# A change to a kernel

A Trainium2 kernel in Tile for eight cores. Each change is traced through the code before it is run; then its result is given, and at the end why.

## The inputs

From the reference program:

~~~python
kernel_name = 'mk_conv_preact_d2_conv_nchw1024_ae31a1'
~~~

The reference program's inputs, by name, type and shape, before any split over the cores:

~~~text
x: bfloat16 [128, 1024, 14, 14]
L1_conv_w1: bfloat16 [256, 1024, 1, 1]
L1_conv_w2: bfloat16 [256, 256, 3, 3]
L1_conv_w3: bfloat16 [1024, 256, 1, 1]
L1_conv_g1: bfloat16 [256]
L1_conv_b1: bfloat16 [256]
L1_conv_m1: bfloat16 [256]
L1_conv_v1: bfloat16 [256]
L1_conv_g2: bfloat16 [256]
L1_conv_b2: bfloat16 [256]
L1_conv_m2: bfloat16 [256]
L1_conv_v2: bfloat16 [256]
L1_conv_g3: bfloat16 [1024]
L1_conv_b3: bfloat16 [1024]
L1_conv_m3: bfloat16 [1024]
L1_conv_v3: bfloat16 [1024]
~~~

## The kernel

This version passes the check below.

~~~python
import concourse.tile as tile
from concourse import mybir, bass
from concourse.libnrt import (PhysicalAddress, get_dma_mask_from_physical,
                              logical_to_physical_core_id)
from concourse.masks import make_identity
ENG = mybir.EngineType
POOL = ENG.Pool
GROUPS = [list(range(8))]
BF, F32 = mybir.dt.bfloat16, mybir.dt.float32
ACT = mybir.ActivationFunctionType
ALU = mybir.AluOpType
S = 196
F = 8 * S
EPS = 1e-5
N_ROOT = 2
N_PEER = (128 - N_ROOT) // 7
REST = N_PEER - N_ROOT
PERIOD = 7.1
SINGLES = 6
FILL_UNTIL = 60.0
X_BUFS = 6
SLOTS = 5
NEAR, FAR = (1, 2, 3), (4, 5, 6, 7)
def input_shard_spec():
    return {}
def route(arm):
    rank = arm.logical % 8
    me = int(arm) % 128
    root = logical_to_physical_core_id(arm.logical - rank, arm.node_id_4)
    pa = PhysicalAddress.from_phys(root, node_id=arm.node_id_4)
    mask = 0 if rank == 0 else get_dma_mask_from_physical(me, root)
    return rank, mask, {"pid": pa.pnc, "routing_id": pa.rid}
def leaves(arm):
    me = int(arm) % 128
    to = []
    for r in range(1, 8):
        phys = logical_to_physical_core_id(arm.logical + r, arm.node_id_4)
        pa = PhysicalAddress.from_phys(phys, node_id=arm.node_id_4)
        mask = get_dma_mask_from_physical(me, phys)
        to.append((mask & -mask, {"pid": pa.pnc, "routing_id": pa.rid}))
    return to
def image_of(rank, n):
    return N_ROOT * rank + n if n < N_ROOT else REST * rank + 8 * N_ROOT - REST - N_ROOT + n
class Plan:
    SAME, CROSS = 0.125, 0.2
    def __init__(self):
        self.steps = []
        self.by_name = {}
    def add(self, name, engine, time, due, run, after=(), ready=0.0, lag=0.0, urgent=False):
        step = dict(name=name, engine=engine, time=time, due=due, run=run, ready=ready, lag=lag, urgent=urgent,
                    after=[a for a in after if a is not None], start=None)
        self.steps.append(step)
        self.by_name[name] = step
        return name
    def order(self, filler=None):
        by_name = self.by_name
        for step in self.steps:
            step["after"] = [by_name[a] for a in step["after"] if a in by_name]
        waiting = list(self.steps)
        free, done = {}, []
        def can_start(step):
            t = step["ready"]
            for a in step["after"]:
                if a["start"] is None:
                    return None
                t = max(t, a["start"] + a["time"] + a["lag"] + (self.SAME if a["engine"] == step["engine"] else self.CROSS))
            return t
        while waiting:
            best = None
            options = {}
            for step in waiting:
                r = can_start(step)
                if r is not None:
                    options.setdefault(step["engine"], []).append((max(r, free.get(step["engine"], 0.0)), step))
            for engine, found in options.items():
                now = min(t for t, _ in found)
                t, step = min(((t, o) for t, o in found if t <= now + 1e-9), key=lambda c: c[1]["due"])
                for t2, o in found:
                    if o["urgent"] and o["due"] < step["due"] and t2 < t + step["time"] - 0.12 and t2 - t < 0.5:
                        fits = [c for c in found if c[0] + c[1]["time"] <= t2 + 0.1]
                        t, step = min(fits, key=lambda c: (c[1]["due"])) if fits else (t2, o)
                        break
                if best is None or t < best[0]:
                    best = t, step
            t, step = best
            step["start"] = t
            free[step["engine"]] = t + step["time"]
            waiting.remove(step)
            done.append(step)
        done.sort(key=lambda o: o["start"])
        out, pe = [], None
        for step in done:
            if step["engine"] == "PE":
                if filler and pe is not None:
                    gap = step["start"] - pe
                    time, last, run = filler
                    if step["start"] < last:
                        out += [run] * max(0, int((gap - 0.15) / time))
                pe = step["start"] + step["time"]
            out.append(step["run"])
        return out
def kernel(tc, ins, outs):
    nc = tc.nc
    v, act, pe = nc.vector, nc.scalar, nc.tensor
    xv = ins["x"].rearrange("n (p k) h w -> n p (k h w)", k=8)
    ov = outs[0].rearrange("n (p k) h w -> n p (k h w)", k=8)
    w1, w2, w3 = (ins[f"L1_conv_w{i}"] for i in (1, 2, 3))
    from contextlib import ExitStack
    with ExitStack() as es:
        es.enter_context(tc.manual_schedule(engines={ENG.PE, ENG.Activation, ENG.DVE, ENG.SP}))
        const = es.enter_context(tc.sbuf_pool(name="const", bufs=1))
        work = es.enter_context(tc.sbuf_pool(name="work", bufs=2))
        small = es.enter_context(tc.sbuf_pool(name="small", bufs=3))
        psum = es.enter_context(tc.psum_pool(name="psum", bufs=2))
        pid = nc.sync.partition_id()
        bases = nc.sync.snap(pid * N_ROOT), nc.sync.snap(pid * REST)
        near = [const.tile([128, 3, F], BF, name=f"near{b}") for b in range(SLOTS)]
        far = [const.tile([128, 4, F], BF, name=f"far{b}") for b in range(SLOTS)]
        w1n = const.tile([128, 2, 1024], BF, name="w1n")
        w2n = const.tile([128, 2, 256 * 9], BF, name="w2n")
        w3n = const.tile([128, 8, 256], BF, name="w3n")
        xb = [const.tile([128, F], BF, name=f"x{b}")[:] for b in range(X_BUFS - 2)]
        xb += [w[:].rearrange("p a b -> p (a b)")[:, :F] for w in (w1n, w3n)]
        xt = {}
        def load(n):
            xt[n] = xb[n % X_BUFS]
            return dict(out=xt[n], in_=xv[bass.ds(image_of(0, n) + bases[n >= N_ROOT], 1)].rearrange("n p f -> p (n f)"))
        ident = const.tile([128, 128], BF, name="ident")
        make_identity(nc, ident[:])
        warm = const.tile([128, 1], F32, name="warm")
        eps = const.tile([128, 1], F32, name="eps")
        v.memset(eps[:], EPS)
        raw = const.tile([128, 4, 12], BF, name="raw")
        w1v = w1.rearrange("(p j) c h w -> p j (c h w)", j=2)
        w2v = w2.rearrange("(p j) i h w -> p j (i h w)", j=2)
        act.dma_start(out=w1n[:, 0], in_=w1v[:, 0])
        act.activation(out=warm[:], in_=eps[:], func=ACT.Sqrt)
        nc.sync.dma_start(**load(0))
        nc.sync.dma_start(out=w1n[:, 1], in_=w1v[:, 1])
        for j in range(2):
            nc.sync.dma_start(out=w2n[:, j], in_=w2v[:, j])
        nc.sync.dma_start(**load(1))
        nc.sync.dma_start(out=w3n[:], in_=w3.rearrange("(p k) i h w -> p k (i h w)", k=8))
        g4 = const.tile([128, 128], F32, name="g4")
        nc.gpsimd.memset(g4[:], 0.25)
        nc.gpsimd.affine_select(out=g4[:].rearrange("p (g f) -> p g f", f=4), in_=g4[:].rearrange("p (g f) -> p g f", f=4),
                                pattern=[[-4, 32], [0, 4]], compare_op=ALU.is_ge, fill=0.0, base=0, channel_multiplier=1)
        nc.gpsimd.affine_select(out=g4[:].rearrange("p (g f) -> p g f", f=4), in_=g4[:].rearrange("p (g f) -> p g f", f=4),
                                pattern=[[4, 32], [0, 4]], compare_op=ALU.is_ge, fill=0.0, base=3, channel_multiplier=-1)
        for i, k0, k in ((1, 0, 2), (2, 2, 2), (3, 4, 8)):
            for a, c in enumerate("vgmb"):
                (nc.sync if i == 3 else nc.gpsimd).dma_start(out=raw[:, a, k0:k0 + k],
                                                             in_=ins[f"L1_conv_{c}{i}"].rearrange("(p k) -> p k", k=k))
        nc.sync.dma_start(**load(2))
        nc.sync.dma_start(**load(3))
        pads = [const.tile([128, 2, 16, 16], BF, name=f"pad{b}") for b in range(3)]
        for p in pads:
            nc.gpsimd.memset(p[:], 0.0)
        inv_all = const.tile([128, 12], F32, name="inv_all")
        sh_all = const.tile([128, 12], F32, name="sh_all")
        inv3b = const.tile([128, 8, S], BF, name="inv3b")
        inv = {1: inv_all[:, 0:2], 2: inv_all[:, 2:4], 3: inv_all[:, 4:12]}
        sh = {1: sh_all[:, 0:2], 2: sh_all[:, 2:4], 3: sh_all[:, 4:12]}
        sd12 = const.tile([128, 12], F32, name="sd12")
        def batch_norms():
            return [
                lambda: act.activation(out=sd12[:], in_=raw[:, 0], func=ACT.Sqrt, bias=eps[:]),
                lambda: v.reciprocal(out=sd12[:], in_=sd12[:]),
                lambda: v.tensor_tensor(out=inv_all[:], in0=sd12[:], in1=raw[:, 1], op=ALU.mult),
                lambda: v.tensor_tensor(out=sd12[:], in0=inv_all[:], in1=raw[:, 2], op=ALU.mult),
                lambda: v.tensor_tensor(out=sh_all[:], in0=raw[:, 3], in1=sd12[:], op=ALU.subtract),
                lambda: nc.gpsimd.tensor_copy(out=inv3b[:], in_=inv[3].rearrange("p (k o) -> p k o", o=1).to_broadcast([128, 8, S])),
            ]
        w1t = const.tile([128, 8, 256], BF, name="w1t")
        w2t = const.tile([128, 2, 9, 256], BF, name="w2t")
        w3t = const.tile([128, 2, 1024], BF, name="w3t")
        def turn(blocks):
            bank = psum.tile([128, 2, 512], F32, name="c3", tag="c3", bufs=2)
            ps = bank[:].rearrange("p a b -> p (a b)").bitcast(BF)[:, :128 * len(blocks)].rearrange("p (b o) -> p b o", o=128)
            for b, blk in enumerate(blocks):
                pe.transpose(ps[:, b], blk, ident[:])
            return ps
        w1b = w1n[:].rearrange("p j (q k) -> p j k q", k=8)
        w2b = w2n[:].rearrange("p j (q i t) -> p j i t q", i=2, t=9)
        w3b = w3n[:].rearrange("p k (q j) -> p k j q", j=2)
        def turn_w1(j):
            return turn([w1b[:, j, k] for k in range(8)]), w1t[:, :, j * 128:(j + 1) * 128]
        def turn_w2(j, i):
            return turn([w2b[:, j, i, t] for t in range(9)]), w2t[:, i, :, j * 128:(j + 1) * 128]
        def turn_w3(j):
            return turn([w3b[:, k, j] for k in range(8)]), w3t[:, j].rearrange("p (k o) -> p k o", k=8)
        idle = psum.tile([128, 512], F32, name="idle", tag="idle", bufs=1)
        def stream():
            for _ in range(3):
                pe.matmul(idle[:, 0:128], ident[:], ident[:], start=True, stop=True)
        xn, xa, sq, tt, h2, ot, coef = {}, {}, {}, {}, {}, {}, {}
        def run(*steps):
            for f in steps:
                f()
        class Norm:
            def __init__(self, *images):
                self.images = images
                self.w = w = len(images)
                self.st = small.tile([128, 2, 4, 6], F32, name="st")
                self.mv = small.tile([128, 2, 2], F32, name="mv")
                self.m = small.tile([128, 2], F32, name="m")
                self.c = small.tile([128, 9, 2], F32, name="c")
                self.bk = small.tile([128, 2, 8], F32, name="bk")
                self.q, self.nv, self.sd, self.a, self.w_, self.s, self.A, self.nb, self.q2 = (self.c[:, i, 0:w] for i in range(9))
                self.mean = self.m[:, 0:w]
            def stats(self, *pieces):
                def one(piece):
                    u, c = divmod(piece, 4)
                    return lambda: v.bn_stats(out=self.st[:, u, c], in_=xt[self.images[u]][:, c * 392:(c + 1) * 392])
                return [one(p) for p in pieces]
            def moments(self):
                mv, w = self.mv, self.w
                agg = [lambda u=u: v.bn_aggr(out=mv[:, u], in_=self.st[:, u].rearrange("p c s -> p (c s)")) for u in range(w)]
                if w == 1:
                    return agg + [lambda: v.scalar_tensor_tensor(out=mv[:, 0, 1:2], in0=mv[:, 0, 0:1], scalar=mv[:, 0, 0:1],
                                                                 in1=mv[:, 0, 1:2], op0=ALU.mult, op1=ALU.add)]
                return agg + [
                    lambda: v.tensor_tensor(out=self.q, in0=mv[:, :, 0], in1=mv[:, :, 0], op=ALU.mult),
                    lambda: v.tensor_tensor(out=mv[:, :, 1], in0=mv[:, :, 1], in1=self.q, op=ALU.add)]
            def groups(self):
                w = self.w
                self.ps = psum.tile([128, 2, 2], F32, name="gs", tag="gs", bufs=1)
                pe.matmul(self.ps[:, 0:w].rearrange("p u e -> p (u e)"), g4[:], self.mv[:, 0:w].rearrange("p u e -> p (u e)"),
                          start=True, stop=True)
            def variance(self):
                ps, w = self.ps, self.w
                return [
                    lambda: v.tensor_copy(out=self.mean, in_=ps[:, 0:w, 0]),
                    lambda: v.tensor_tensor(out=self.q, in0=self.mean, in1=self.mean, op=ALU.mult),
                    lambda: v.tensor_tensor(out=self.nv, in0=self.q, in1=ps[:, 0:w, 1], op=ALU.subtract),
                    lambda: v.tensor_scalar(out=self.nv, in0=self.nv, scalar1=0.0, scalar2=None, op0=ALU.min)]
            def root1(self):
                act.activation(out=self.sd, in_=self.nv, func=ACT.Sqrt, scale=-1.0, bias=eps[:])
            def gain(self):
                first = [
                    lambda: v.reciprocal(out=self.a, in_=self.sd),
                    lambda: v.tensor_scalar(out=self.a, in0=self.a, scalar1=1.0 / S, scalar2=1.0, op0=ALU.mult, op1=ALU.add)]
                if self.w == 1:
                    return first + [lambda: v.scalar_tensor_tensor(out=self.w_, in0=self.nv, scalar=self.a, in1=self.a,
                                                                   op0=ALU.mult, op1=ALU.mult)]
                return first + [
                    lambda: v.tensor_tensor(out=self.q2, in0=self.a, in1=self.nv, op=ALU.mult),
                    lambda: v.tensor_tensor(out=self.w_, in0=self.q2, in1=self.a, op=ALU.mult)]
            def root2(self):
                act.activation(out=self.sd, in_=self.w_, func=ACT.Sqrt, scale=-1.0, bias=eps[:])
            def scale(self):
                return [
                    lambda: v.reciprocal(out=self.s, in_=self.sd),
                    lambda: v.tensor_tensor(out=self.s, in0=self.s, in1=self.a, op=ALU.mult)]
            def apply(self, u):
                n = self.images[u]
                xn[n] = work.tile([128, 8, S], BF, name="xn")
                v.tensor_scalar(out=xn[n][:].rearrange("p k s -> p (k s)"), in0=xt[n], scalar1=self.m[:, u:u + 1],
                                scalar2=self.s[:, u:u + 1], op0=ALU.subtract, op1=ALU.mult)
            def shift(self):
                for u, n in enumerate(self.images):
                    coef[n] = self.A[:, u:u + 1], self.bk[:, u]
                return [
                    lambda: v.tensor_tensor(out=self.A, in0=self.a, in1=self.s, op=ALU.add),
                    lambda: v.scalar_tensor_tensor(out=self.nb, in0=self.A, scalar=1.0, in1=self.mean, op0=ALU.subtract, op1=ALU.mult),
                ] + [lambda u=u: v.tensor_scalar(out=self.bk[:, u], in0=sh[3], scalar1=self.nb[:, u:u + 1], scalar2=None,
                                                 op0=ALU.subtract) for u in range(self.w)]
        def resid(n, lo, hi, engine=act):
            if n not in xa:
                xa[n] = work.tile([128, F], BF, name="xa", bufs=3)
            A, bk = coef[n]
            for k in range(lo, hi):
                part = slice(k * S, (k + 1) * S)
                if engine is act:
                    act.activation(out=xa[n][:, part], in_=xt[n][:, part], func=ACT.Identity, scale=A, bias=bk[:, k:k + 1])
                else:
                    v.tensor_scalar(out=xa[n][:, part], in0=xt[n][:, part], scalar1=A, scalar2=bk[:, k:k + 1],
                                    op0=ALU.mult, op1=ALU.add)
        c1, c2, c3 = {}, {}, {}
        def conv1(n):
            bank = psum.tile([128, 512], F32, name="c1", tag="c1", bufs=1)
            c1[n] = bank[:, 0:2 * S].rearrange("p (j s) -> p j s", j=2)
            for j in range(2):
                for k in range(8):
                    pe.matmul(c1[n][:, j], w1t[:, k, j * 128:(j + 1) * 128], xn[n][:, k], start=k == 0, stop=k == 7)
        def square1(n):
            sq[n] = work.tile([128, 2, S], BF, name="sq")
            act.activation(out=sq[n][:], in_=c1[n], func=ACT.Square, bias=1.0)
        def pad(n):
            for j in range(2):
                v.tensor_scalar(out=pads[n % 3][:, j, 1:15, 1:15], in0=sq[n][:, j].rearrange("p (h w) -> p h w", w=14),
                                scalar1=inv[1][:, j:j + 1], scalar2=sh[1][:, j:j + 1], op0=ALU.mult, op1=ALU.add)
        def conv2(n, js=(0, 1)):
            if 0 in js:
                c2[n] = psum.tile([128, 2, S], F32, name="c2", tag="c2", bufs=1)
            for j in js:
                for i in range(2):
                    for t in range(9):
                        dy, dx = divmod(t, 3)
                        pe.matmul(c2[n][:, j].rearrange("p (h w) -> p h w", w=14), w2t[:, i, t, j * 128:(j + 1) * 128],
                                  pads[n % 3][:, i, dy:dy + 14, dx:dx + 14],
                                  start=i == 0 and t == 0, stop=i == 1 and t == 8)
        def square2(n):
            sq[n] = work.tile([128, 2, S], BF, name="sq2")
            act.activation(out=sq[n][:], in_=c2[n][:], func=ACT.Square, bias=1.0)
        def affine2(n):
            h2[n] = work.tile([128, 2, S], BF, name="h2")
            for j in range(2):
                v.tensor_scalar(out=h2[n][:, j], in0=sq[n][:, j], scalar1=inv[2][:, j:j + 1], scalar2=sh[2][:, j:j + 1],
                                op0=ALU.mult, op1=ALU.add)
        def conv3(n, q):
            c3[n, q] = ps = psum.tile([128, 2, 512], F32, name="c3", tag="c3", bufs=2)
            for k4 in range(4):
                k = q * 4 + k4
                dst = ps[:, k4 // 2, (k4 % 2) * S:(k4 % 2 + 1) * S]
                for j in range(2):
                    pe.matmul(dst, w3t[:, j, k * 128:(k + 1) * 128], h2[n][:, j], start=j == 0, stop=j == 1)
        def square3(n, q):
            if q == 0:
                tt[n] = work.tile([128, 8, S], BF, name="t")
            act.activation(out=tt[n][:, q * 4:q * 4 + 4].rearrange("p (b e) s -> p b (e s)", e=2),
                           in_=c3[n, q][:, :, 0:2 * S], func=ACT.Square, bias=1.0)
        def mul(n, part=slice(0, 8)):
            v.tensor_tensor(out=tt[n][:, part], in0=tt[n][:, part], in1=inv3b[:, part], op=ALU.mult)
        def add(n, part=slice(0, 8)):
            if n not in ot:
                ot[n] = work.tile([128, F], BF, name="ot", bufs=4)
            part2 = slice(part.start * S, part.stop * S)
            v.tensor_tensor(out=ot[n][:, part2], in0=tt[n][:, part].rearrange("p k s -> p (k s)"), in1=xa[n][:, part2], op=ALU.add)
        with tc.collective(replica_groups=GROUPS, shared_outs=[l[:] for l in near + far], sems=3 * SLOTS + 3) as cc:
            dn, df, free = (cc.sems[i * SLOTS:(i + 1) * SLOTS] for i in range(3))
            told, dn0, df0 = cc.sems[3 * SLOTS:]
            lo, hi = slice(0, 4), slice(4, 8)
            halves = slice(0, F // 2), slice(F // 2, F)
            def send(n, half=None):
                b = n % SLOTS
                part = slice(0, F) if half is None else halves[half]
                sn, sf = (dn0, df0) if half == 0 else (dn[b], df[b])
                for arm in tc.SwitchCoreId([POOL], n=128):
                    rank, mask, dst = route(arm)
                    if rank == 0:
                        if half == 0:
                            cc.wait_entry_barrier(synchronizes=[])
                        if n >= SLOTS:
                            for m, d in leaves(arm):
                                cc.remote_sem_update(free[b], dma_engine_mask=m, local_sem=told,
                                                     release=[near[b][:], far[b][:]], **d)
                        cc.wait_inc(sn, 48, acquire=[near[b][:, :, part]])
                        cc.wait_inc(sf, 32, acquire=[far[b][:, :, part]])
                        if n == N_PEER - 1:
                            cc.wait_inc(told, 7 * (N_PEER - SLOTS), block_collective=True)
                        continue
                    if n >= SLOTS:
                        cc.wait_inc(free[b], 1, block_collective=True)
                    if rank in NEAR:
                        cc.remote_dma(near[b][:, rank - 1, part], ot[n][:, part], remote_sem=sn, dma_engine_mask=mask, **dst)
                    else:
                        cc.remote_dma(far[b][:, rank - 4, part], ot[n][:, part], remote_sem=sf, dma_engine_mask=mask, **dst)
            def move(n, nxt):
                ld = load(nxt) if nxt is not None and nxt < N_PEER else None
                with tc.If(pid == 0) as c:
                    if n is not None:
                        b = n % SLOTS
                        parts = halves if n == 0 else [slice(0, F)]
                        for part in parts if n < N_ROOT else []:
                            nc.sync.dma_start(out=ov[image_of(0, n)][:, part], in_=ot[n][:, part])
                        for part in parts:
                            for r in NEAR:
                                nc.sync.dma_start(out=ov[image_of(r, n)][:, part], in_=near[b][:, r - 1, part])
                            for r in FAR:
                                nc.sync.dma_start(out=ov[image_of(r, n)][:, part], in_=far[b][:, r - 4, part])
                if ld is not None:
                    with c.Else():
                        nc.sync.dma_start(**ld)
            def put(engine, turned):
                ps, dst = turned
                act.copy(out=dst, in_=ps) if engine is act else v.tensor_copy(out=dst, in_=ps)
            N = N_PEER
            plan = Plan()
            step = plan.add
            FIRST = 22.0
            names = {}
            def chain(prefix, engine, times, due, fns, after, **kw):
                last = None
                for i, (time, fn) in enumerate(zip(times, fns)):
                    last = step(f"{prefix}.{i}", engine, time, due + 0.01 * i, fn, (after if last is None else [last]), **kw)
                return last
            def loaded(n):
                return f"load{n}" if n >= 4 else None
            ARRIVE = {0: 12.9, 1: 18.6, 2: 22.2, 3: 23.4}
            singles = SINGLES
            groups = [(n,) for n in range(singles)] + [(n, n + 1) for n in range(singles, N, 2)]
            group_of = {n: g for g in groups for n in g}
            def due(n, off):
                return FIRST + PERIOD * n + off
            banks = []
            def weight(name, time, make, when, arrive, engine, evac, pieces=1):
                box = {}
                def turn_it():
                    box["p"], box["d"] = make()
                prev = banks[-2] if len(banks) > 1 else []
                order = [f"turn.{banks_names[-1]}"] if banks_names else []
                step(f"turn.{name}", "PE", time, when, turn_it, after=prev + order, ready=arrive)
                ends = []
                size = 9 if name.startswith("w2") else 8
                for p in range(pieces):
                    lo_, hi_ = p * size // pieces, (p + 1) * size // pieces
                    ends.append(step(f"put.{name}.{p}", engine, evac / pieces + 0.05, when + 0.3 + 0.1 * p,
                                     lambda lo_=lo_, hi_=hi_: put(act if engine == "ACT" else v,
                                                                  (box["p"][:, lo_:hi_], box["d"][:, lo_:hi_])),
                                     after=[f"turn.{name}"] + ends[-1:]))
                banks.append(ends[-1:])
                banks_names.append(name)
            banks_names = []
            weight("w10", 0.86, lambda: turn_w1(0), 12.0, 11.7, "ACT", 0.9)
            weight("w11", 0.86, lambda: turn_w1(1), 13.0, 13.8, "ACT", 0.9)
            weight("w20", 0.9, lambda: turn_w2(0, 0), 17.5, 15.6, "ACT", 0.95, 3)
            weight("w21", 0.9, lambda: turn_w2(0, 1), 18.5, 15.6, "ACT", 0.95, 3)
            weight("w22", 0.6, lambda: turn_w2(1, 0), 21.8, 17.4, "DVE", 0.67)
            weight("w23", 0.6, lambda: turn_w2(1, 1), 22.2, 17.4, "ACT", 0.95)
            weight("w30", 0.55, lambda: turn_w3(0), 24.0, 20.4, "ACT", 0.9)
            weight("w31", 0.55, lambda: turn_w3(1), 24.5, 20.4, "DVE", 0.6)
            W1 = ["put.w10.0", "put.w11.0"]
            W2 = [["put.w20.2", "put.w21.2"], ["put.w22.0", "put.w23.0"]]
            W3 = ["put.w30.0", "put.w31.0"]
            bns = batch_norms()
            step("bn.0", "ACT", 0.2, 20.0, bns[0], ready=20.6)
            bn = chain("bnv", "DVE", [0.14, 0.08, 0.08, 0.08], 20.5, bns[1:5], ["bn.0"])
            step("bn.5", "Pool", 1.5, 22.0, bns[5], [bn])
            for n in range(4, N):
                step(f"load{n}", "SP", 1.2, due(n, -20), lambda n=n: move(None, n),
                     [f"xa{n - 6}.{k}" for k in range(8)] + [f"apply{n - 6}"] if n >= 6 else
                     ["turn.w10", "turn.w11"] if n == 4 else ["turn.w30", "turn.w31"], ready=21.4, lag=2.0)
            prev_group = None
            for g in groups:
                n, w = g[0], len(g)
                norm = Norm(*g)
                tag = f"n{n}"
                st = norm.stats(*range(4 * w))
                marks = []
                for p, f in enumerate(st):
                    m_ = g[p // 4]
                    marks.append(step(f"{tag}.st{p}", "DVE", 0.48, due(n, -7.2 - 0.48 * (4 * w - p)), f, [loaded(m_)],
                                      ready=ARRIVE.get(m_, 0)))
                mo = norm.moments()
                end = chain(f"{tag}.mo", "DVE", [0.09] * w + [0.13 if w == 1 else 0.07] * 2, due(n, -7.1), mo, marks)
                step(f"{tag}.gs", "PE", 0.16, due(n, -7.0), norm.groups, [end, prev_group and f"{prev_group}.va.2"])
                va = chain_va = None
                for i in range(4):
                    va = step(f"{tag}.va.{i}", "DVE", 0.07, due(n, -6.8) + 0.01 * i, lambda norm=norm, i=i: norm.variance()[i](),
                              [f"{tag}.gs" if i == 0 else va])
                step(f"{tag}.r1", "ACT", 0.19, due(n, -6.5), norm.root1, [va], urgent=True)
                ga = norm.gain()
                end = chain(f"{tag}.ga", "DVE", [0.08, 0.07] + ([0.13] if w == 1 else [0.07, 0.07]), due(n, -6.2), ga, [f"{tag}.r1"])
                step(f"{tag}.r2", "ACT", 0.19, due(n, -5.8), norm.root2, [end], urgent=True)
                end = chain(f"{tag}.sc", "DVE", [0.08, 0.07], due(n, -5.5), norm.scale(), [f"{tag}.r2"])
                for u, m_ in enumerate(g):
                    step(f"apply{m_}", "DVE", 0.6, due(m_, -4.5), lambda norm=norm, u=u: norm.apply(u), [end, f"conv1.{m_ - 2}"])
                chain(f"{tag}.sh", "DVE", [0.07, 0.07] + [0.13] * w, due(n, -2.0), norm.shift(), [end, bn])
                if n == 0:
                    for o in plan.steps:
                        o["urgent"] |= o["name"].startswith(f"{tag}.") or o["name"] == "apply0"
                prev_group = tag
            for n in range(N):
                g = group_of[n]
                sh_end = f"n{g[0]}.sh.{1 + len(g)}"
                for k in range(8):
                    step(f"xa{n}.{k}", "ACT", 0.44, due(n, -1.0 + 1.0 * k), lambda n=n, k=k: resid(n, k, k + 1),
                         [sh_end, f"xa{n}.{k - 1}" if k else None] + ([f"add{n - 3}.{h}" for h in range(2)] if k == 0 else []))
                step(f"conv1.{n}", "PE", 1.62, due(n, -3.3), lambda n=n: conv1(n), [f"apply{n}", f"square1.{n - 1}"] + W1)
                step(f"square1.{n}", "ACT", 0.38, due(n, -1.6), lambda n=n: square1(n), [f"conv1.{n}", f"pad{n - 2}"], urgent=True)
                step(f"pad{n}", "DVE", 0.48, due(n, -1.2), lambda n=n: pad(n), [f"square1.{n}", f"conv2.{n - 3}.1", bn], urgent=True)
                step(f"conv2.{n}.0", "PE", 1.82, due(n, 0), lambda n=n: conv2(n, [0]), [f"pad{n}", f"square2.{n - 1}"] + W2[0])
                step(f"conv2.{n}.1", "PE", 1.82, due(n, 0.1), lambda n=n: conv2(n, [1]), [f"conv2.{n}.0"] + W2[1])
                step(f"square2.{n}", "ACT", 0.38, due(n, 3.6), lambda n=n: square2(n), [f"conv2.{n}.1", f"affine2.{n - 2}"], urgent=True)
                step(f"affine2.{n}", "DVE", 0.48, due(n, 4.0), lambda n=n: affine2(n), [f"square2.{n}", f"conv3.{n - 2}.1"], urgent=True)
                for q in range(2):
                    step(f"conv3.{n}.{q}", "PE", 0.81, due(n, 5.2 + 0.1 * q), lambda n=n, q=q: conv3(n, q),
                         [f"affine2.{n}", f"square3.{n - 1}.{q}", f"conv3.{n}.0" if q else None] + W3)
                    step(f"square3.{n}.{q}", "ACT", 0.70, due(n, 5.5 + q), lambda n=n, q=q: square3(n, q),
                         [f"conv3.{n}.{q}", f"square3.{n}.0" if q else f"add{n - 2}.0", f"add{n - 2}.1"])
                halved = n == 0
                for h in range(2 if halved else 1):
                    part = (lo, hi)[h] if halved else slice(0, 8)
                    time = 0.48 if halved else 0.89
                    sq_ends = [f"square3.{n}.{h}"] if halved else [f"square3.{n}.0", f"square3.{n}.1"]
                    step(f"mul{n}.{h}", "DVE", time, due(n, 6.2 + h), lambda n=n, part=part: mul(n, part), sq_ends + ["bn.5"],
                         urgent=n == 0)
                    step(f"add{n}.{h}", "DVE", time, due(n, 6.7 + h), lambda n=n, part=part: add(n, part),
                         [f"mul{n}.{h}"] + [f"xa{n}.{k}" for k in range(part.start, part.stop)] + ([f"add{n}.0"] if h else []),
                         urgent=n == 0)
                    step(f"send{n}.{h}", "Pool", 0.5, due(n, 9), lambda n=n, h=h, halved=halved: send(n, h if halved else None),
                         [f"add{n}.{h}", f"send{n - 1}.{1 if n == 1 else 0}" if h == 0 else f"send{n}.0"])
                step(f"store{n}", "SP", 0.1, due(n, 9), lambda n=n: move(n, None), [f"send{n}.{1 if halved else 0}"])
            for f in plan.order(filler=(0.33, FILL_UNTIL, stream)):
                f()
~~~

## The check

Each version is built for the chip and then run in the instruction-level simulator with its race detector on. The run must end, and the outputs must be finite and agree with the reference within bounds. A version can fail by a data race, a semaphore race, a deadlock, NaN or inf, wrong values, a read of memory that it has not written, or a refusal by the build. The simulator fills memory that was never written with NaN and refuses most reads of bytes that still belong to an earlier tile. Tile gives a tile its slot at its first write; tiles of one tag take their slots in the order in which the code first writes them, while other ready work may be reordered; a deadlock over slots is found when the kernel is built. The race detector takes semaphore waits and drains, with what follows from them, as order. Queue order serves between TensorE's matmuls and transposes, except in the row-tile case below; on another engine it does not order a compute instruction's write after an earlier compute instruction's read, whatever the distance. It also counts as data races, when nothing orders them, two engines on one PSUM bank and 32-partition quadrant, reads included; two matmuls from different row tiles of one tiling mode into one bank and quadrant; and two Pool instructions in which different Q7 cores both read or both write the same 16 partitions, the cores being counted from each operand's start partition. A wait on an engine's compute instruction covers its earlier compute instructions. Most reads of SBUF or PSUM bytes last written under another tensor's name are refused, padding included.

## Change 1, to the kernel above

~~~diff
--- before.py
+++ after.py
@@ -15,6 +15,10 @@
 N_ROOT = 2
 N_PEER = (128 - N_ROOT) // 7
 REST = N_PEER - N_ROOT
+DUE = dict(stats=-7.2, moments=-7.1, sums=-7.0, variance=-6.8, root1=-6.5, gain=-6.2, root2=-5.8, scale=-5.5, apply=-4.5,
+           shift=-2.0, xa=-1.0, xa_step=1.0, conv1=-3.3, square1=-1.6, pad=-1.2, conv2=0.0, square2=3.6, affine2=4.0,
+           conv3=5.2, square3=5.5, mul=6.2, add=6.7)
+HOLD = 0.5
 PERIOD = 7.1
 SINGLES = 6
 FILL_UNTIL = 60.0
@@ -42,7 +46,7 @@
 def image_of(rank, n):
     return N_ROOT * rank + n if n < N_ROOT else REST * rank + 8 * N_ROOT - REST - N_ROOT + n
 class Plan:
-    SAME, CROSS = 0.125, 0.2
+    SAME, CROSS = {"DVE": 0.125}, 0.2
     def __init__(self):
         self.steps = []
         self.by_name = {}
@@ -63,7 +67,7 @@
             for a in step["after"]:
                 if a["start"] is None:
                     return None
-                t = max(t, a["start"] + a["time"] + a["lag"] + (self.SAME if a["engine"] == step["engine"] else self.CROSS))
+                t = max(t, a["start"] + a["time"] + a["lag"] + (self.SAME.get(a["engine"], 0.0) if a["engine"] == step["engine"] else self.CROSS))
             return t
         while waiting:
             best = None
@@ -76,7 +80,7 @@
                 now = min(t for t, _ in found)
                 t, step = min(((t, o) for t, o in found if t <= now + 1e-9), key=lambda c: c[1]["due"])
                 for t2, o in found:
-                    if o["urgent"] and o["due"] < step["due"] and t2 < t + step["time"] - 0.12 and t2 - t < 0.5:
+                    if o["urgent"] and o["due"] < step["due"] and t2 < t + step["time"] - 0.12 and t2 - t < HOLD:
                         fits = [c for c in found if c[0] + c[1]["time"] <= t2 + 0.1]
                         t, step = min(fits, key=lambda c: (c[1]["due"])) if fits else (t2, o)
                         break
@@ -110,7 +114,7 @@
         es.enter_context(tc.manual_schedule(engines={ENG.PE, ENG.Activation, ENG.DVE, ENG.SP}))
         const = es.enter_context(tc.sbuf_pool(name="const", bufs=1))
         work = es.enter_context(tc.sbuf_pool(name="work", bufs=2))
-        small = es.enter_context(tc.sbuf_pool(name="small", bufs=3))
+        small = es.enter_context(tc.sbuf_pool(name="small", bufs=6))
         psum = es.enter_context(tc.psum_pool(name="psum", bufs=2))
         pid = nc.sync.partition_id()
         bases = nc.sync.snap(pid * N_ROOT), nc.sync.snap(pid * REST)
@@ -432,7 +436,8 @@
                      [f"xa{n - 6}.{k}" for k in range(8)] + [f"apply{n - 6}"] if n >= 6 else
                      ["turn.w10", "turn.w11"] if n == 4 else ["turn.w30", "turn.w31"], ready=21.4, lag=2.0)
             prev_group = None
-            for g in groups:
+            for gi, g in enumerate(groups):
+                old = groups[gi - 6] if gi >= 6 else ()
                 n, w = g[0], len(g)
                 norm = Norm(*g)
                 tag = f"n{n}"
@@ -440,23 +445,23 @@
                 marks = []
                 for p, f in enumerate(st):
                     m_ = g[p // 4]
-                    marks.append(step(f"{tag}.st{p}", "DVE", 0.48, due(n, -7.2 - 0.48 * (4 * w - p)), f, [loaded(m_)],
+                    marks.append(step(f"{tag}.st{p}", "DVE", 0.48, due(n, DUE["stats"] - 0.48 * (4 * w - p)), f, [loaded(m_)] + [f"xa{o}.7" for o in old],
                                       ready=ARRIVE.get(m_, 0)))
                 mo = norm.moments()
-                end = chain(f"{tag}.mo", "DVE", [0.09] * w + [0.13 if w == 1 else 0.07] * 2, due(n, -7.1), mo, marks)
-                step(f"{tag}.gs", "PE", 0.16, due(n, -7.0), norm.groups, [end, prev_group and f"{prev_group}.va.2"])
+                end = chain(f"{tag}.mo", "DVE", [0.09] * w + [0.13 if w == 1 else 0.07] * 2, due(n, DUE["moments"]), mo, marks)
+                step(f"{tag}.gs", "PE", 0.16, due(n, DUE["sums"]), norm.groups, [end, prev_group and f"{prev_group}.va.2"])
                 va = chain_va = None
                 for i in range(4):
-                    va = step(f"{tag}.va.{i}", "DVE", 0.07, due(n, -6.8) + 0.01 * i, lambda norm=norm, i=i: norm.variance()[i](),
+                    va = step(f"{tag}.va.{i}", "DVE", 0.07, due(n, DUE["variance"]) + 0.01 * i, lambda norm=norm, i=i: norm.variance()[i](),
                               [f"{tag}.gs" if i == 0 else va])
-                step(f"{tag}.r1", "ACT", 0.19, due(n, -6.5), norm.root1, [va], urgent=True)
+                step(f"{tag}.r1", "ACT", 0.19, due(n, DUE["root1"]), norm.root1, [va], urgent=True)
                 ga = norm.gain()
-                end = chain(f"{tag}.ga", "DVE", [0.08, 0.07] + ([0.13] if w == 1 else [0.07, 0.07]), due(n, -6.2), ga, [f"{tag}.r1"])
-                step(f"{tag}.r2", "ACT", 0.19, due(n, -5.8), norm.root2, [end], urgent=True)
-                end = chain(f"{tag}.sc", "DVE", [0.08, 0.07], due(n, -5.5), norm.scale(), [f"{tag}.r2"])
+                end = chain(f"{tag}.ga", "DVE", [0.08, 0.07] + ([0.13] if w == 1 else [0.07, 0.07]), due(n, DUE["gain"]), ga, [f"{tag}.r1"])
+                step(f"{tag}.r2", "ACT", 0.19, due(n, DUE["root2"]), norm.root2, [end], urgent=True)
+                end = chain(f"{tag}.sc", "DVE", [0.08, 0.07], due(n, DUE["scale"]), norm.scale(), [f"{tag}.r2"])
                 for u, m_ in enumerate(g):
-                    step(f"apply{m_}", "DVE", 0.6, due(m_, -4.5), lambda norm=norm, u=u: norm.apply(u), [end, f"conv1.{m_ - 2}"])
-                chain(f"{tag}.sh", "DVE", [0.07, 0.07] + [0.13] * w, due(n, -2.0), norm.shift(), [end, bn])
+                    step(f"apply{m_}", "DVE", 0.6, due(m_, DUE["apply"]), lambda norm=norm, u=u: norm.apply(u), [end, f"conv1.{m_ - 2}"])
+                chain(f"{tag}.sh", "DVE", [0.07, 0.07] + [0.13] * w, due(n, DUE["shift"]), norm.shift(), [end, bn])
                 if n == 0:
                     for o in plan.steps:
                         o["urgent"] |= o["name"].startswith(f"{tag}.") or o["name"] == "apply0"
@@ -465,28 +470,28 @@
                 g = group_of[n]
                 sh_end = f"n{g[0]}.sh.{1 + len(g)}"
                 for k in range(8):
-                    step(f"xa{n}.{k}", "ACT", 0.44, due(n, -1.0 + 1.0 * k), lambda n=n, k=k: resid(n, k, k + 1),
+                    step(f"xa{n}.{k}", "ACT", 0.44, due(n, DUE["xa"] + DUE["xa_step"] * k), lambda n=n, k=k: resid(n, k, k + 1),
                          [sh_end, f"xa{n}.{k - 1}" if k else None] + ([f"add{n - 3}.{h}" for h in range(2)] if k == 0 else []))
-                step(f"conv1.{n}", "PE", 1.62, due(n, -3.3), lambda n=n: conv1(n), [f"apply{n}", f"square1.{n - 1}"] + W1)
-                step(f"square1.{n}", "ACT", 0.38, due(n, -1.6), lambda n=n: square1(n), [f"conv1.{n}", f"pad{n - 2}"], urgent=True)
-                step(f"pad{n}", "DVE", 0.48, due(n, -1.2), lambda n=n: pad(n), [f"square1.{n}", f"conv2.{n - 3}.1", bn], urgent=True)
-                step(f"conv2.{n}.0", "PE", 1.82, due(n, 0), lambda n=n: conv2(n, [0]), [f"pad{n}", f"square2.{n - 1}"] + W2[0])
-                step(f"conv2.{n}.1", "PE", 1.82, due(n, 0.1), lambda n=n: conv2(n, [1]), [f"conv2.{n}.0"] + W2[1])
-                step(f"square2.{n}", "ACT", 0.38, due(n, 3.6), lambda n=n: square2(n), [f"conv2.{n}.1", f"affine2.{n - 2}"], urgent=True)
-                step(f"affine2.{n}", "DVE", 0.48, due(n, 4.0), lambda n=n: affine2(n), [f"square2.{n}", f"conv3.{n - 2}.1"], urgent=True)
+                step(f"conv1.{n}", "PE", 1.62, due(n, DUE["conv1"]), lambda n=n: conv1(n), [f"apply{n}", f"square1.{n - 1}"] + W1)
+                step(f"square1.{n}", "ACT", 0.38, due(n, DUE["square1"]), lambda n=n: square1(n), [f"conv1.{n}", f"pad{n - 2}"], urgent=True)
+                step(f"pad{n}", "DVE", 0.48, due(n, DUE["pad"]), lambda n=n: pad(n), [f"square1.{n}", f"conv2.{n - 3}.1", bn], urgent=True)
+                step(f"conv2.{n}.0", "PE", 1.82, due(n, DUE["conv2"]), lambda n=n: conv2(n, [0]), [f"pad{n}", f"square2.{n - 1}"] + W2[0])
+                step(f"conv2.{n}.1", "PE", 1.82, due(n, DUE["conv2"] + 0.1), lambda n=n: conv2(n, [1]), [f"conv2.{n}.0"] + W2[1])
+                step(f"square2.{n}", "ACT", 0.38, due(n, DUE["square2"]), lambda n=n: square2(n), [f"conv2.{n}.1", f"affine2.{n - 2}"], urgent=True)
+                step(f"affine2.{n}", "DVE", 0.48, due(n, DUE["affine2"]), lambda n=n: affine2(n), [f"square2.{n}", f"conv3.{n - 2}.1"], urgent=True)
                 for q in range(2):
-                    step(f"conv3.{n}.{q}", "PE", 0.81, due(n, 5.2 + 0.1 * q), lambda n=n, q=q: conv3(n, q),
+                    step(f"conv3.{n}.{q}", "PE", 0.81, due(n, DUE["conv3"] + 0.1 * q), lambda n=n, q=q: conv3(n, q),
                          [f"affine2.{n}", f"square3.{n - 1}.{q}", f"conv3.{n}.0" if q else None] + W3)
-                    step(f"square3.{n}.{q}", "ACT", 0.70, due(n, 5.5 + q), lambda n=n, q=q: square3(n, q),
+                    step(f"square3.{n}.{q}", "ACT", 0.70, due(n, DUE["square3"] + q), lambda n=n, q=q: square3(n, q),
                          [f"conv3.{n}.{q}", f"square3.{n}.0" if q else f"add{n - 2}.0", f"add{n - 2}.1"])
                 halved = n == 0
                 for h in range(2 if halved else 1):
                     part = (lo, hi)[h] if halved else slice(0, 8)
                     time = 0.48 if halved else 0.89
                     sq_ends = [f"square3.{n}.{h}"] if halved else [f"square3.{n}.0", f"square3.{n}.1"]
-                    step(f"mul{n}.{h}", "DVE", time, due(n, 6.2 + h), lambda n=n, part=part: mul(n, part), sq_ends + ["bn.5"],
+                    step(f"mul{n}.{h}", "DVE", time, due(n, DUE["mul"] + h), lambda n=n, part=part: mul(n, part), sq_ends + ["bn.5"],
                          urgent=n == 0)
-                    step(f"add{n}.{h}", "DVE", time, due(n, 6.7 + h), lambda n=n, part=part: add(n, part),
+                    step(f"add{n}.{h}", "DVE", time, due(n, DUE["add"] + h), lambda n=n, part=part: add(n, part),
                          [f"mul{n}.{h}"] + [f"xa{n}.{k}" for k in range(part.start, part.stop)] + ([f"add{n}.0"] if h else []),
                          urgent=n == 0)
                     step(f"send{n}.{h}", "Pool", 0.5, due(n, 9), lambda n=n, h=h, halved=halved: send(n, h if halved else None),
~~~

### Trace

1. The diff in order.
 - New module tables `DUE` and `HOLD = 0.5`.
 - `SAME` changes from 0.125 to `{"DVE": 0.125}`, read by `self.SAME.get(a["engine"], 0.0)`. This changes planned start times on PE, ACT, SP and Pool, and so possibly the emission order.
 - The `0.5` in `order` becomes `HOLD`.
 - Pool `small` goes from `bufs=3` to 6, for tags st, mv, m, c and bk.
 - The group loop gains `gi` and `old = groups[gi - 6]`, and each stats step gains `xa{o}.7` in its `after`.
 - All due offsets are replaced by `DUE[...]`.

2. Do the names and constants resolve? `DUE` is defined at module level before `kernel` runs. stats -7.2, moments -7.1, sums -7.0, variance -6.8, root1 -6.5, gain -6.2, root2 -5.8, scale -5.5, apply -4.5 and shift -2.0 all equal the literals they replace. So do xa -1.0 with step 1.0, conv1 -3.3, square1 -1.6, pad -1.2, conv2 0 and 0.1, square2 3.6, affine2 4.0, conv3 5.2, square3 5.5, mul 6.2 and add 6.7. `HOLD` is the old 0.5. `old` is consumed in a list built at once, so there is no late-binding slip. Only `SAME`, the pool depth and the new edge matter.

3. Can the plan itself stick? If `can_start` returned None for every waiting step, `t, step = best` would raise. N_PEER = 126 // 7 = 18, so the groups are six singles 0..5 and pairs (6,7) to (16,17), twelve in all. For gi = 6, `old` is (0,); for gi = 7 it is (1,); for gi = 11 it is (5,). The new edge makes the stats of (6,7) wait for `xa0.7`. `load6` already waits for `xa0.0` to `xa0.7` and `apply0`, and stats wait for load6, so the edge adds nothing there. The stats of (8,9) need xa1.7, and `load8` needs xa2. Each edge points to a much earlier image, which never depends on the later one. No cycle forms.

4. Can a consumer now be emitted before its producer? A start is at least `a["start"] + a["time"]` plus a gap now possibly 0. Every `time` is positive (smallest 0.07), so the producer's start is strictly smaller and `done.sort` keeps it first. Explicit edges therefore hold; what remains is ordering that no `after` names, and slots.

5. Slots of `small`, with six per tag. The seventh st is first written by the stats of (6,7). The last readers of group 0's A and bk are `resid`, ending with xa0.7, which is emitted earlier by the new edge. m is read by `apply` and the shift chain: load6 needs apply0, and xa0 needs `sh_end`. In the middle, for (8,9), load9 needs apply3, which needs conv1.1, which needs apply1. Last, for (16,17), `old` is group 5; load16 needs apply10, which through conv1.8 leads back past image 5. mv, m, c and bk are first written after their own group's st. No allocation precedes its slot's last reader in emission, so no wait points forward.

6. PSUM slots under the new PE and ACT order.
 - c1, one slot: conv1.n names square1.{n-1}.
 - c2, one slot: conv2.n.0 names square2.{n-1}; both halves of conv2.n precede square2.n.
 - gs, one slot: the matmul names the previous group's va.2, the last reader of `ps` (va.0 precedes it in the chain).
 - c3, two slots: each turn names the put two back, `banks[-2]`. conv3 names both W3 puts, and conv3.n.q names square3.{n-1}.q.
 - idle is touched by PE only.

 Could conv3.n.0 be emitted before conv3.{n-1}.1? The latter needs only affine2.{n-1}, square3.{n-2}.1, conv3.{n-1}.0 and the W3 puts, and is due 7 units earlier. conv3.n.0 must pass square3.{n-1}.0 and affine2.n, which lies behind conv2.n, a far longer chain. The alternation holds.

7. Work tags. xn: apply names conv1.{n-2}. xa, three slots: xa{n}.0 names both add{n-3} pieces. sq: square1.n names pad{n-2}. sq2 names affine2.{n-2}. h2 names conv3.{n-2}.1. t: square3.n.0 names add{n-2}. The dict `sq[n]` is rebound by square2 only after conv2.n, which follows pad n. Each edge is printed and does not rely on the removed gap.

8. ot, four slots, has no edge: add4 waits for send0 and store0, and no wait points forward if both are emitted before it. send0.1 follows add0.1 by about 0.2; store0 follows send0.1 on SP, which at worst sits behind 1.2-long loads. add4 comes about 28 units later in PERIOD terms. Losing 0.125 on same-engine edges does not close that. For n = 17, send13 is as far back, and the Pool chain has 0.5 of work per image.

9. Hand-managed buffers. pads: pad n names conv2.{n-3}.1. xb: load n names xa{n-6} and apply{n-6}; load4 names turn.w10 and turn.w11, load5 the w30 and w31 turns, the last readers of w1n and w3n. Tile orders the DMA write after those emitted reads. near and far: send n+5 releases slot b through `release=[near[b][:], far[b][:]]`, and store n must be emitted before it; the distance is five images, and both queues are nearly empty. Sends stay chained through `send{n - 1}`, so the free, told, dn and df counts are unchanged: 7 × 13 = 91 on told.

10. Space. near and far take 109,760 B; w1n, w2n, w3n 17,408; four x buffers 12,544; w1t, w2t, w3t 17,408; inv3b 3,136; pads 3,072; ident, g4, raw and other small constants about 1,100. The const sum is near 164,400 B. work: 6,272 + 9,408 + 1,568 × 3 + 6,272 + 12,544 = 39,200. small: 352 B a slot, about 416 padded, so six slots take about 2,500. The total is about 206,100 against roughly 208 KiB (212,992) that the Trainium skill's SBUF page gives as usable. Some 6.9 KB remain, so it fits.

11. Races. No instruction or operand is new; every compute access on ACT, DVE and PE goes through tiles whose dependences follow emission order, so a reordered ACT or PE stream gets its own waits. The filler count may change as gaps change, but `stream` writes only `idle` from PE with `start=True`.

12. Weighing. The riskiest new access is the moments' write into the reused c slot of group gi - 6, closed by `[f"xa{o}.7" for o in old]` and the load edge. The implicit ot, near and far ordering keeps tens of units of slack. The forecast is a pass, with a slot deadlock from the shifted order as the leading residual.

Verdict before the run: it passes the check (chance of passing: 92 in 100).

### Result

The version passed the check.

## Why change 1 passed

A near version deadlocked:

~~~text
concourse.bass_interp.DeadlockException: Deadlock detected!
Tile c_212 (needed by I-1490, InstTensorTensor from kernel.py::223) is waiting for a slot of tag 'c' (without tag= or offset=, a tile's tag is its name) of pool 'small' (bufs=3); all of that tag's slots are held by c_197, c_202, c_207.
If the tiles on a line above must be live at the same time, raise bufs= for their tag or give some of them another tag.
Core 0, ins I-1491, InstTensorScalarPtr from kernel.py::244 deadlocked waiting for instruction I-1490, InstTensorTensor from kernel.py::223 to start in instruction I-1491
[cut]
~~~

From that version to this one (the hunks that bear on the fault; 4 others are left out):

~~~diff
--- before.py
+++ after.py
@@ -111,5 +115,5 @@
         const = es.enter_context(tc.sbuf_pool(name="const", bufs=1))
         work = es.enter_context(tc.sbuf_pool(name="work", bufs=2))
-        small = es.enter_context(tc.sbuf_pool(name="small", bufs=3))
+        small = es.enter_context(tc.sbuf_pool(name="small", bufs=6))
         psum = es.enter_context(tc.psum_pool(name="psum", bufs=2))
         pid = nc.sync.partition_id()
@@ -433,5 +437,6 @@
                      ["turn.w10", "turn.w11"] if n == 4 else ["turn.w30", "turn.w31"], ready=21.4, lag=2.0)
             prev_group = None
-            for g in groups:
+            for gi, g in enumerate(groups):
+                old = groups[gi - 6] if gi >= 6 else ()
                 n, w = g[0], len(g)
                 norm = Norm(*g)
@@ -441,21 +446,21 @@
                 for p, f in enumerate(st):
                     m_ = g[p // 4]
-                    marks.append(step(f"{tag}.st{p}", "DVE", 0.48, due(n, -7.2 - 0.48 * (4 * w - p)), f, [loaded(m_)],
+                    marks.append(step(f"{tag}.st{p}", "DVE", 0.48, due(n, DUE["stats"] - 0.48 * (4 * w - p)), f, [loaded(m_)] + [f"xa{o}.7" for o in old],
                                       ready=ARRIVE.get(m_, 0)))
                 mo = norm.moments()
-                end = chain(f"{tag}.mo", "DVE", [0.09] * w + [0.13 if w == 1 else 0.07] * 2, due(n, -7.1), mo, marks)
-                step(f"{tag}.gs", "PE", 0.16, due(n, -7.0), norm.groups, [end, prev_group and f"{prev_group}.va.2"])
+                end = chain(f"{tag}.mo", "DVE", [0.09] * w + [0.13 if w == 1 else 0.07] * 2, due(n, DUE["moments"]), mo, marks)
+                step(f"{tag}.gs", "PE", 0.16, due(n, DUE["sums"]), norm.groups, [end, prev_group and f"{prev_group}.va.2"])
                 va = chain_va = None
                 for i in range(4):
-                    va = step(f"{tag}.va.{i}", "DVE", 0.07, due(n, -6.8) + 0.01 * i, lambda norm=norm, i=i: norm.variance()[i](),
+                    va = step(f"{tag}.va.{i}", "DVE", 0.07, due(n, DUE["variance"]) + 0.01 * i, lambda norm=norm, i=i: norm.variance()[i](),
                               [f"{tag}.gs" if i == 0 else va])
-                step(f"{tag}.r1", "ACT", 0.19, due(n, -6.5), norm.root1, [va], urgent=True)
+                step(f"{tag}.r1", "ACT", 0.19, due(n, DUE["root1"]), norm.root1, [va], urgent=True)
                 ga = norm.gain()
-                end = chain(f"{tag}.ga", "DVE", [0.08, 0.07] + ([0.13] if w == 1 else [0.07, 0.07]), due(n, -6.2), ga, [f"{tag}.r1"])
-                step(f"{tag}.r2", "ACT", 0.19, due(n, -5.8), norm.root2, [end], urgent=True)
-                end = chain(f"{tag}.sc", "DVE", [0.08, 0.07], due(n, -5.5), norm.scale(), [f"{tag}.r2"])
+                end = chain(f"{tag}.ga", "DVE", [0.08, 0.07] + ([0.13] if w == 1 else [0.07, 0.07]), due(n, DUE["gain"]), ga, [f"{tag}.r1"])
+                step(f"{tag}.r2", "ACT", 0.19, due(n, DUE["root2"]), norm.root2, [end], urgent=True)
+                end = chain(f"{tag}.sc", "DVE", [0.08, 0.07], due(n, DUE["scale"]), norm.scale(), [f"{tag}.r2"])
                 for u, m_ in enumerate(g):
-                    step(f"apply{m_}", "DVE", 0.6, due(m_, -4.5), lambda norm=norm, u=u: norm.apply(u), [end, f"conv1.{m_ - 2}"])
-                chain(f"{tag}.sh", "DVE", [0.07, 0.07] + [0.13] * w, due(n, -2.0), norm.shift(), [end, bn])
+                    step(f"apply{m_}", "DVE", 0.6, due(m_, DUE["apply"]), lambda norm=norm, u=u: norm.apply(u), [end, f"conv1.{m_ - 2}"])
+                chain(f"{tag}.sh", "DVE", [0.07, 0.07] + [0.13] * w, due(n, DUE["shift"]), norm.shift(), [end, bn])
                 if n == 0:
                     for o in plan.steps:
~~~

The easiest place to break is the reuse of a `small` slot. `A` and `bk`, kept in `coef`, are read by `resid` up to `xa{n}.7`, long after the norm chain. If the plan emits a later group's first write to `c` before that read, the read that frees the slot can end up depending on work queued behind the instruction that waits for it.

The near version, with `bufs=3` and no `old` edge, did that: `c_212` waits while `c_197, c_202, c_207` hold all three slots, and I-1491 stands behind I-1490. Five tiles per `Norm` fit ids five apart. Likely `c_212` belongs to (6, 7), whose moments write `self.q`, the holders are groups 3, 4 and 5, and I-1491 is group 5's gain; the message names neither the groups nor the reads that keep the slots.

Here `bufs=6` moves the reused slot back to `groups[gi - 6]`, and `[f"xa{o}.7" for o in old]` puts its last `resid` before the new group's stats. Moments follow stats through `marks`, so `c` is never first written earlier.

The starting kernel also has three slots and no edge; it passes, so its emission order protected it. The near version likely already had the changed `SAME`, which would have shifted that order; the hunks left out are not printed. Tile releases a tile only after all its accesses, which fits the message.

On a chip. No chip run of this version is shown, and a pass in the simulator leaves that open.

The trace in hindsight. The forecast was right. Step 5 decided it: the seventh group's first writes follow group 0's last `resid`, by the new edge. Step 3 showed that this edge closes no cycle.

Two sentences of the trace overstate, without touching the verdict. Step 1 says that all due offsets are replaced, but the loads keep `due(n, -20)` and the sends and stores keep `due(n, 9)`. Step 3 says that the edge adds nothing for (6, 7), but pieces 4 to 7 of its stats name only load7, which waits for image 1, so the edge does add `xa0.7` to them; the moments need every piece and so wait for load6 anyway. Recounted: 18 images a peer, 12 groups, `old` from (0,) to (5,), 91 counts on `told`, 352 B a `small` slot, about 206,100 B in all.

Step 8 (`ot`), the `near` and `far` order in step 9 and the `conv3` order in step 6 rested on planned timing, not an edge. The pass settles them for this order only; other values of `PERIOD` or `HOLD` are not run.

To carry over. When a change alters a planner's timing constants, check for each rotating tag that the plan has an explicit edge from the slot's last reader to the next first write. Set the edge's distance equal to `bufs`, as six groups and `bufs=6` are here.
